# A change to a kernel

A Trainium2 kernel in Tile for eight cores. Each change is traced through the code before it is run; then its result is given, and at the end why.

## The inputs

From the reference program:

~~~python
kernel_name = 'mk_conv_preact_d1_conv_nchw256_988218'
_drawn_inputs = setup_float32
def setup_float32(seed: int = 0):
    np.random.seed(seed)
    _w = jnp.asarray
    def _rec_inputs():
        import jax
        import jax.numpy as jnp
        _gk = jax.random.key(0)
        x = -0.000125 + 0.9999 * jax.random.normal(jax.random.fold_in(_gk, 1), (8, 256, 128, 128), jnp.float32)
        return x
    x = _rec_inputs()
    def _L0_conv_setup():
        import jax, jax.numpy as jnp
        import numpy as np
        B, C, H, W = (8, 256, 128, 128)
        HEADS = 16
        HEADC = C // HEADS
        EPS = 1e-05
        def _layernorm(x, w, b):
            mean = jnp.mean(x, axis=-1, keepdims=True)
            std = jnp.std(x, axis=-1, keepdims=True, ddof=1)
            return (x - mean) / (std + EPS) * w + b
        key = jax.random.key(0)
        k1, k2 = jax.random.split(key)
        x = jax.random.normal(k1, (B, C, H, W), dtype=jnp.float32)
        w_qkv = jax.random.normal(k2, (3 * C, C), dtype=jnp.float32) * (1.0 / np.sqrt(C))
        b_qkv = jnp.zeros((3 * C,), dtype=jnp.float32)
        kln_w = jnp.ones((HEADS, HEADC), dtype=jnp.float32)
        kln_b = jnp.zeros((HEADS, HEADC), dtype=jnp.float32)
        vln_w = jnp.ones((HEADS, HEADC), dtype=jnp.float32)
        vln_b = jnp.zeros((HEADS, HEADC), dtype=jnp.float32)
        return {'x': x, 'w_qkv': w_qkv, 'b_qkv': b_qkv, 'kln_w': kln_w, 'kln_b': kln_b, 'vln_w': vln_w, 'vln_b': vln_b}
    _L0_conv_all = _L0_conv_setup()
    _L0_conv_in = {k: v for k, v in _L0_conv_all.items() if k in ('w_qkv', 'b_qkv', 'kln_w', 'kln_b', 'vln_w', 'vln_b', )}
    del _L0_conv_all
    return {
        "x": x,
        "L0_conv_w_qkv": _L0_conv_in["w_qkv"],
        "L0_conv_b_qkv": _L0_conv_in["b_qkv"],
        "L0_conv_kln_w": _L0_conv_in["kln_w"],
        "L0_conv_kln_b": _L0_conv_in["kln_b"],
        "L0_conv_vln_w": _L0_conv_in["vln_w"],
        "L0_conv_vln_b": _L0_conv_in["vln_b"],
    }
def setup_float32(seed=0):
    import zlib
    import numpy as np
    out = dict(_drawn_inputs(seed))
    spreads = {'L0_conv_b_qkv': (0.0, 0.1),
     'L0_conv_kln_w': (1.0, 0.2),
     'L0_conv_kln_b': (0.0, 0.1),
     'L0_conv_vln_w': (1.0, 0.2),
     'L0_conv_vln_b': (0.0, 0.1)}
    factors = {}
    for name, (base, spread) in spreads.items():
        noise = np.random.default_rng([zlib.crc32(name.encode()), seed]).standard_normal(out[name].shape)
        drawn = base * np.exp(spread * noise) if base else spread * noise
        out[name] = jnp.asarray(drawn.astype(out[name].dtype))
    for name, factor in factors.items():
        out[name] = (out[name] * factor).astype(out[name].dtype)
    return out
def setup_inputs():
    return {k: jnp.asarray(v).astype(jnp.bfloat16) for k, v in setup_float32(0).items()}
~~~

## The kernel

This version passes the check below.

~~~python
import ml_dtypes
import numpy as np
import concourse.bass as bass
from concourse import libnrt, mybir
from concourse.libnrt import get_dma_mask_from_physical
BF = mybir.dt.bfloat16
F32 = mybir.dt.float32
AF = mybir.ActivationFunctionType
ALU = mybir.AluOpType
AX = mybir.AxisListType
ET = mybir.EngineType
B, C, HW = 8, 256, 16384
NCORE = 8
TOK = HW // NCORE
HEADS, D = 16, 16
NS = 8
CT = 512
FREE_INC = 2
NX = 3
LAG = 7
NG = 2
GN_EPS, LN_EPS = 1e-5, 1e-5
def input_shard_spec():
    return {"x": (None, None, ("core_a", "core_b", "hbm"), None)}
def _constants():
    p = np.arange(128)
    dh_d, dh_h = p // 8, p % 8
    ho_h, ho_o = p // 16, p % 16
    same = (dh_h[:, None] == dh_h[None, :]).astype(np.float32)
    rm = np.zeros((16, 16), np.float32)
    rm[:15, :15] = np.eye(15)
    rm[15, :15] = -1
    b = {}
    for side, base in (("q", 0), ("k", 16), ("v", 32)):
        m = np.zeros((3, 128, 128), np.float32)
        for row in range(384):
            h, w = row // 48, row % 48 - base
            if 0 <= w < 16:
                for d in range(16):
                    center = 0.0 if side == "q" else 1 / 16
                    m[row // 128, row % 128, d * 8 + h] = (d == w) - center
        b["P" + side] = m.transpose(1, 0, 2).reshape(128, 384)
    b["mask"] = same
    b["ident"] = np.eye(128, dtype=np.float32)
    esel = (dh_d[:, None] == np.arange(16)[None, :]).astype(np.float32)
    b["esel"] = esel
    eselT = np.zeros((128, 128), np.float32)
    eselT[:16] = esel.T
    b["eselT"] = eselT
    ones2 = np.zeros((128, 128), np.float32)
    ones2[:2] = 1
    b["ones2"] = ones2
    par = np.zeros((128, 2, 128), np.float32)
    for a in range(2):
        for j in range(128):
            par[8 * a + dh_h[j], a, j] = 1
    b["parsel"] = par.reshape(128, 256)
    f = {}
    f["dmask"] = esel
    f["rc"] = same * rm[dh_d][:, dh_d]
    f["rb"] = same * (dh_d[None, :] == 15)
    hsame = (ho_h[:, None] == dh_h[None, :]).astype(np.float32)
    f["rmnat"] = hsame * rm[ho_o][:, dh_d]
    f["e15nat"] = hsame * (dh_d[None, :] == 15)
    f["ident32"] = np.eye(128, dtype=np.float32)
    g = (p[:, None] // 8 == np.arange(16)[None, :]).astype(np.float32)
    f["gm"] = g / (8 * NCORE)
    gT = np.zeros((128, 128), np.float32)
    gT[:16] = g.T
    f["gmT"] = gT
    sel = np.zeros((128, 2), np.float32)
    sel[0, 0] = sel[1, 1] = 1
    f["rowsel"] = sel
    def pack(t):
        at, off = {}, 0
        for n, v in t.items():
            at[n] = (off, off + v.shape[1])
            off += v.shape[1]
        return at, np.concatenate(list(t.values()), axis=1)
    return pack(b), pack(f)
def kernel(tc, ins, outs):
    nc = tc.nc
    out = outs[0]
    x_in, w_in = ins["x"], ins["L0_conv_w_qkv"]
    b_in = ins["L0_conv_b_qkv"]
    V, A, T, G, S = nc.vector, nc.scalar, nc.tensor, nc.gpsimd, nc.sync
    (bat, btab), (fat, ftab) = _constants()
    bdram = nc.inline_tensor(btab.astype(ml_dtypes.bfloat16), name="ctab_b")
    fdram = nc.inline_tensor(ftab.astype(np.float32), name="ctab_f")
    with (
        tc.sbuf_pool(name="main", bufs=1) as mp,
        tc.sbuf_pool(name="work", bufs=2) as wp,
        tc.psum_pool(name="kvps", bufs=2) as kvpp,
        tc.psum_pool(name="gps", bufs=1) as gpp,
        tc.psum_pool(name="ops", bufs=2) as opp,
        tc.psum_pool(name="sps", bufs=1) as spp,
    ):
        xt = [mp.tile([128, 2, TOK], BF, name=f"x{b}") for b in range(B)]
        xn = [mp.tile([128, 2, TOK], BF, name=f"xn{i}") for i in range(NX)]
        NY = 2
        yb = [mp.tile([128, 16, 128], BF, name=f"y{i}") for i in range(NY)]
        slot = [mp.tile([128, 7, CT], BF, name=f"slot{i}") for i in range(NS)]
        gr = [mp.tile([16, 8, 256], BF, name=f"gr{i}") for i in range(NG)]
        gnr = [mp.tile([16, 8, 4], F32, name=f"gnr{i}") for i in range(B)]
        ctb = mp.tile([128, btab.shape[1]], BF, name="ctb")
        ctf = mp.tile([128, ftab.shape[1]], F32, name="ctf")
        wnat = mp.tile([128, 6, 256], BF, name="wnat")
        WT = mp.tile([128, 2, 512], BF, name="WT")
        Wq2 = mp.tile([128, 2, 256], BF, name="Wq2")
        bq2 = mp.tile([128, 2], BF, name="bq2")
        BvT = mp.tile([128, 2, 128], BF, name="BvT")
        biasm = mp.tile([128, 512], BF, name="biasm")
        lnw = mp.tile([16, 4, 16], BF, name="lnw")
        bnat = mp.tile([16, 48], BF, name="bnat")
        vnat = mp.tile([128, 2, 2], BF, name="vnat")
        brow = mp.tile([2, 768], BF, name="brow")
        tok = mp.tile([16, 1], F32, name="tok")
        gneps = mp.tile([16, 1], F32, name="gneps")
        act0 = mp.tile([16, 1], F32, name="act0")
        cb = lambda n: ctb[:, bat[n][0] : bat[n][1]]
        cf = lambda n: ctf[:, fat[n][0] : fat[n][1]]
        pid = S.partition_id()
        xsrc = [x_in[b].rearrange("(a p) h w -> p a (h w)", p=128) for b in range(B)]
        for a in range(2):
            S.dma_start(out=xt[0][:, a, :], in_=xsrc[0][:, a, :])
        A.dma_start(out=wnat[:], in_=w_in[:, :].rearrange("(t p) c -> p t c", p=128))
        A.dma_start(out=ctb[:], in_=bdram[:, :])
        A.dma_start(out=ctf[:], in_=fdram[:, :])
        with nc.allow_non_contiguous_dma(reason="small parameter vectors"):
            for i, n in enumerate(("kln_w", "kln_b")):
                A.dma_start(out=lnw[:, i, :], in_=ins["L0_conv_" + n][:, :])
            A.dma_start(out=bnat[:], in_=b_in[:].rearrange("(h w) -> h w", w=48))
            for i, n in enumerate(("vln_w", "vln_b")):
                A.dma_start(
                    out=vnat[:, :, i],
                    in_=ins["L0_conv_" + n][:, :].rearrange("(a h) o -> (h o) a", a=2),
                )
            A.dma_start(out=brow[:], in_=b_in[:].rearrange("(o n) -> o n", o=1).broadcast_to([2, 768]))
        for b in range(1, B):
            S.dma_start(out=xt[b][:], in_=xsrc[b])
        V.memset(gneps[:], GN_EPS)
        V.memset(tok[:], 0.0)
        A.activation(out=act0[:], in_=gneps[:], func=AF.Sqrt)
        V.memset(biasm[:], 0.0)
        def small(shape, name, dt=F32):
            return spp.tile(shape, dt, name=name, tag="s")
        stS, st2, stb = {}, {}, {}
        def gn_stats(b):
            s6 = wp.tile([128, 2, 4, 6], F32, name="s6")
            mv = wp.tile([128, 2, 2], F32, name="mv")
            for a in range(2):
                for q in range(4):
                    V.bn_stats(out=s6[:, a, q, :], in_=xt[b][:, a, q * 512 : (q + 1) * 512])
                    if q < 3:
                        yield
                V.bn_aggr(out=mv[:, a, :], in_=s6[:, a, :, :])
                if a == 0:
                    yield
            e2 = wp.tile([128, 2, 1], F32, name="e2")
            V.tensor_tensor(out=e2[:], in0=mv[:, :, 0:1], in1=mv[:, :, 0:1], op=ALU.mult)
            V.tensor_tensor(out=mv[:, :, 1:2], in0=mv[:, :, 1:2], in1=e2[:], op=ALU.add)
            yield
            ps = small([16, 4], "psgn")
            T.matmul(ps[:], lhsT=cf("gm"), rhs=mv[:].rearrange("p a s -> p (a s)"), start=True, stop=True)
            yield
            s = wp.tile([16, 4], F32, name="gns")
            V.tensor_copy(out=s[:], in_=ps[:])
            inc = cc.remote_dma_broadcast_einops(gnr[b][:], s[:], remote_sem=cc.sems[b], repeat="R p f -> S p R f")
            cc.wait_inc(cc.sems[b], inc, acquire=[gnr[b][:]])
        def gn_finish(b):
            r = wp.tile([16, 4], F32, name="gnred")
            V.tensor_reduce(out=r[:], in_=gnr[b][:].rearrange("p r f -> p f r"), axis=AX.X, op=ALU.add)
            rv = r[:].rearrange("p (a s) -> p a s", s=2)
            m2 = wp.tile([16, 2, 1], F32, name="gnm2")
            V.tensor_tensor(out=m2[:], in0=rv[:, :, 0:1], in1=rv[:, :, 0:1], op=ALU.mult)
            V.tensor_tensor(out=m2[:], in0=rv[:, :, 1:2], in1=m2[:], op=ALU.subtract)
            st = wp.tile([16, 2, 2], F32, name="gnst")
            A.activation(out=m2[:], in_=m2[:], func=AF.Sqrt, bias=gneps[:])
            if b:
                yield
            V.reciprocal(out=st[:, :, 0:1], in_=m2[:])
            V.scalar_tensor_tensor(
                out=st[:, :, 1:2], in0=rv[:, :, 0:1], scalar=-1.0, in1=st[:, :, 0:1], op0=ALU.mult, op1=ALU.mult
            )
            if b:
                yield
            ps = small([128, 4], "psst")
            T.matmul(ps[:], lhsT=cf("gmT")[0:16, :], rhs=st[:].rearrange("p a s -> p (a s)"), start=True, stop=True)
            if b:
                yield
            sb = wp.tile([128, 2, 2], F32, name="stb")
            V.tensor_copy(out=sb[:].rearrange("p a s -> p (a s)"), in_=ps[:])
            n = 4 if b == 0 else 1
            w = TOK // n
            for q in range(n):
                for a in range(2):
                    V.tensor_scalar(
                        out=xn[b % NX][:, a, q * w : (q + 1) * w],
                        in0=xt[b][:, a, q * w : (q + 1) * w],
                        scalar1=sb[:, a, 0:1],
                        scalar2=sb[:, a, 1:2],
                        op0=ALU.mult,
                        op1=ALU.add,
                    )
                    yield
        def setup_kv_weights():
            for ct in range(2):
                ps = small([128, 2, 2, 128], "psw")
                for si, side in enumerate("kv"):
                    for a in range(2):
                        for rt in range(3):
                            T.matmul(
                                ps[:, si, a, :],
                                lhsT=wnat[:, a * 3 + rt, ct * 128 : (ct + 1) * 128],
                                rhs=cb("P" + side)[:, rt * 128 : (rt + 1) * 128],
                                start=rt == 0,
                                stop=rt == 2,
                            )
                A.activation(out=WT[:, ct, :], in_=ps[:].rearrange("p s a j -> p (s a j)"), func=AF.Copy)
            bc = wp.tile([2, 512], F32, name="bc", bufs=1)
            bs = wp.tile([2, 16], F32, name="bs", bufs=1)
            hi = wp.tile([2, 512], BF, name="bhi", bufs=1)
            lo = wp.tile([2, 512], F32, name="blo", bufs=1)
            bview = brow[:].rearrange("p (h w) -> p h w", w=48)
            for si in range(2):
                src = bview[:, :, 16 * (si + 1) : 16 * (si + 2)]
                V.tensor_reduce(out=bs[:], in_=src, axis=AX.X, op=ALU.add)
                V.tensor_scalar(out=bs[:], in0=bs[:], scalar1=1 / 16, scalar2=None, op0=ALU.mult)
                for a in range(2):
                    V.tensor_tensor(
                        out=bc[:, si * 256 + a * 128 : si * 256 + (a + 1) * 128].rearrange("p (d h) -> p h d", h=8),
                        in0=src[:, a * 8 : (a + 1) * 8, :],
                        in1=bs[:, a * 8 : (a + 1) * 8].rearrange("p (h o) -> p h o", o=1).broadcast_to([2, 8, 16]),
                        op=ALU.subtract,
                    )
            V.tensor_copy(out=hi[:], in_=bc[:])
            V.tensor_tensor(out=lo[:], in0=bc[:], in1=hi[:], op=ALU.subtract)
            V.tensor_scalar(out=lo[:], in0=lo[:], scalar1=cf("rowsel")[0:2, 1:2], scalar2=None, op0=ALU.mult)
            V.scalar_tensor_tensor(
                out=biasm[0:2, :], in0=hi[:], scalar=cf("rowsel")[0:2, 0:1], in1=lo[:], op0=ALU.mult, op1=ALU.add
            )
        def setup_out_weights():
            for a in range(2):
                ps = small([128, 48], "pspar")
                T.matmul(
                    ps[:, 0:32],
                    lhsT=cb("parsel")[0:16, a * 128 : (a + 1) * 128],
                    rhs=lnw[:, 0:2, :].rearrange("p i d -> p (i d)"),
                    start=True,
                    stop=True,
                )
                T.matmul(
                    ps[:, 32:48],
                    lhsT=cb("parsel")[0:16, a * 128 : (a + 1) * 128],
                    rhs=bnat[:, 0:16],
                    start=True,
                    stop=True,
                )
                pm = wp.tile([128, 3, 16], F32, name="pm")
                V.tensor_tensor(
                    out=pm[:],
                    in0=ps[:].rearrange("p (i d) -> p i d", d=16),
                    in1=cf("dmask").rearrange("p (i d) -> p i d", i=1).broadcast_to([128, 3, 16]),
                    op=ALU.mult,
                )
                pc = wp.tile([128, 3], F32, name="pc")
                V.tensor_reduce(out=pc[:], in_=pm[:], axis=AX.X, op=ALU.add)
                ps2 = small([128, 256], "pswq")
                for rt in range(3):
                    T.matmul(
                        ps2[:],
                        lhsT=cb("Pq")[:, rt * 128 : (rt + 1) * 128],
                        rhs=wnat[:, a * 3 + rt, :],
                        start=rt == 0,
                        stop=rt == 2,
                    )
                uv = wp.tile([128, 2, 257], F32, name="uv", bufs=1)
                wq = wp.tile([128, 257], F32, name="wqp", bufs=1)
                V.tensor_scalar(out=wq[:, 0:256], in0=ps2[:], scalar1=1 / HW, scalar2=None, op0=ALU.mult)
                V.tensor_scalar(out=wq[:, 256:257], in0=pc[:, 2:3], scalar1=1 / HW, scalar2=None, op0=ALU.mult)
                for i in range(2):
                    V.tensor_scalar(out=uv[:, i, :], in0=wq[:], scalar1=pc[:, i : i + 1], scalar2=None, op0=ALU.mult)
                ps3 = small([128, 257], "pswq2")
                T.matmul(ps3[:], lhsT=cf("rc"), rhs=uv[:, 0, :], start=True, stop=False)
                T.matmul(ps3[:], lhsT=cf("rb"), rhs=uv[:, 1, :], start=False, stop=True)
                V.tensor_copy(out=Wq2[:, a, :], in_=ps3[:, 0:256])
                V.tensor_copy(out=bq2[:, a : a + 1], in_=ps3[:, 256:257])
                xv = wp.tile([128, 128], F32, name="xv", bufs=1)
                vf = wp.tile([128, 2], F32, name="vf", bufs=1)
                V.tensor_copy(out=vf[:], in_=vnat[:, a, :])
                V.tensor_scalar(out=xv[:], in0=cf("rmnat"), scalar1=vf[:, 0:1], scalar2=None, op0=ALU.mult)
                V.scalar_tensor_tensor(
                    out=xv[:], in0=cf("e15nat"), scalar=vf[:, 1:2], in1=xv[:], op0=ALU.mult, op1=ALU.add
                )
                ps4 = small([128, 128], "psbv")
                T.matmul(ps4[:], lhsT=xv[:], rhs=cf("ident32"), start=True, stop=True)
                V.tensor_copy(out=BvT[:, a, :], in_=ps4[:])
        gtile = {}
        ysq = {}
        def kv_project(j, pr):
            b, g = j // 4, j % 4
            if pr == 0:
                ysq[j] = (yb[j % NY], wp.tile([128, 16, 128], BF, name="sq"))
            y, sq = ysq[j]
            ps = kvpp.tile([128, 2, 512], F32, name="kv")
            for t in range(2):
                at = g * 512 + pr * 256 + t * 128
                T.matmul(ps[:, t, :], lhsT=cb("ones2"), rhs=biasm[:], start=True, stop=False)
                for ct in range(2):
                    T.matmul(
                        ps[:, t, :],
                        lhsT=xn[b % NX][:, ct, at : at + 128],
                        rhs=WT[:, ct, :],
                        start=False,
                        stop=ct == 1,
                    )
            A.activation(
                out=sq[:, pr * 8 : pr * 8 + 8, :],
                in_=ps[:].rearrange("p t (s j) -> p (t s) j", j=128),
                func=AF.Square,
            )
            A.activation(
                out=y[:, pr * 8 : pr * 8 + 8, 0:120],
                in_=ps[:].rearrange("p t (s j) -> p (t s) j", j=128)[:, :, 0:120],
                func=AF.Copy,
            )
        sdev = {}
        def kv_sum(j):
            sq = ysq[j][1]
            t1 = wp.tile([128, 16, 64], BF, name="t1", bufs=1)
            V.tensor_tensor(out=t1[:], in0=sq[:, :, 0:64], in1=sq[:, :, 64:128], op=ALU.add)
            t2 = wp.tile([128, 16, 32], BF, name="t2", bufs=1)
            V.tensor_tensor(out=t2[:], in0=t1[:, :, 0:32], in1=t1[:, :, 32:64], op=ALU.add)
            t3 = wp.tile([128, 16, 16], BF, name="t3", bufs=1)
            V.tensor_tensor(out=t3[:], in0=t2[:, :, 0:16], in1=t2[:, :, 16:32], op=ALU.add)
            ss = wp.tile([128, 16, 8], F32, name="ss")
            V.tensor_tensor(out=ss[:], in0=t3[:, :, 0:8], in1=t3[:, :, 8:16], op=ALU.add)
            sd = wp.tile([128, 16, 8], F32, name="sd")
            A.activation(out=sd[:], in_=ss[:], func=AF.Sqrt, scale=1 / 15)
            sdev[j] = sd
        def kv_scale(j):
            y, sd = ysq[j][0], sdev[j]
            V.tensor_scalar(out=y[:, :, 120:128], in0=sd[:], scalar1=LN_EPS, scalar2=None, op0=ALU.add)
            yv = y[:].rearrange("p (t s a) j -> p t s a j", s=2, a=2)
            pr = wp.tile([128, 4, 2, 8], F32, name="pr")
            rp = wp.tile([128, 4, 2, 8], BF, name="rp")
            V.tensor_tensor(out=pr[:], in0=yv[:, :, 0, :, 120:128], in1=yv[:, :, 1, :, 120:128], op=ALU.mult)
            with nc.allow_low_precision(reason="bf16 operand of the scaling"):
                V.reciprocal(out=rp[:], in_=pr[:])
            for a in range(2):
                ka = y[:].rearrange("p (t s a) (d h) -> p t s a d h", s=2, a=2, h=8)[:, :, 0, a]
                V.tensor_tensor(
                    out=ka,
                    in0=ka,
                    in1=rp[:, :, a, :].rearrange("p t (o h) -> p t o h", o=1).broadcast_to([128, 4, 16, 8]),
                    op=ALU.mult,
                )
        def kv_gram(j):
            b, g, y = j // 4, j % 4, ysq[j][0]
            if g == 0:
                gtile[b] = gpp.tile([128, 2, 128], F32, name="gacc")
            for t in range(4):
                for a in range(2):
                    first = g == 0 and t == 0 and a == 0
                    last = g == 3 and t == 3
                    T.matmul(
                        gtile[b][:, a, :],
                        lhsT=y[:, t * 4 + 2 + a, :],
                        rhs=y[:, t * 4 + a, :],
                        start=first,
                        stop=last,
                        skip_group_check=True,
                    )
        amat = {}
        def g_chain(b):
            mask2 = cb("mask").rearrange("p (o j) -> p o j", o=1).broadcast_to([128, 2, 128])
            gm = wp.tile([128, 2, 128], BF, name="gmk")
            V.tensor_tensor(out=gm[:], in0=gtile[b][:], in1=mask2, op=ALU.mult)
            yield
            ps = small([16, 256], "psge")
            T.matmul(ps[:], lhsT=cb("esel"), rhs=gm[:].rearrange("p a j -> p (a j)"), start=True, stop=True)
            s = wp.tile([16, 256], BF, name="gs")
            A.activation(out=s[:], in_=ps[:], func=AF.Copy)
            r = gr[b % NG]
            inc = cc.remote_dma_broadcast_einops(r[:], s[:], remote_sem=cc.sems[8 + b], repeat="R p f -> S p R f")
            cc.wait_inc(cc.sems[8 + b], inc, acquire=[r[:]])
            yield
            ps = small([128, 256], "psgr")
            for k in range(8):
                T.matmul(ps[:], lhsT=cb("eselT")[0:16, :], rhs=r[:, k, :], start=k == 0, stop=k == 7)
            gf = wp.tile([128, 2, 128], BF, name="gf")
            V.tensor_tensor(out=gf[:], in0=ps[:].rearrange("p (a j) -> p a j", a=2), in1=mask2, op=ALU.mult)
            yield
            ps2 = small([128, 2, 128], "psm")
            for a in range(2):
                T.matmul(ps2[:, a, :], lhsT=gf[:, a, :], rhs=BvT[:, a, :], start=True, stop=True)
            mm = wp.tile([128, 2, 128], BF, name="mm")
            V.tensor_copy(out=mm[:], in_=ps2[:])
            yield
            ps3 = small([128, 2, 2, 128], "psa")
            for a in range(2):
                for ct in range(2):
                    T.matmul(
                        ps3[:, ct, a, :],
                        lhsT=Wq2[:, a, ct * 128 : (ct + 1) * 128],
                        rhs=mm[:, a, :],
                        start=True,
                        stop=True,
                    )
            at = wp.tile([128, 2, 256], BF, name="at")
            A.activation(out=at[:], in_=ps3[:].rearrange("p c a o -> p c (a o)"), func=AF.Copy)
            yield
            ps4 = small([128, 2], "psc")
            for a in range(2):
                T.matmul(ps4[:, a : a + 1], lhsT=mm[:, a, :], rhs=bq2[:, a : a + 1], start=True, stop=True)
            co = wp.tile([128, 2], F32, name="co")
            V.tensor_copy(out=co[:], in_=ps4[:])
            amat[b] = (at, co)
        def out_tile(k):
            b, q = k // 8, k % 8
            a, s0 = q // 4, q % 4 * CT
            at, co = amat[b]
            ps = opp.tile([128, CT], F32, name="po")
            for ct in range(2):
                T.matmul(
                    ps[:],
                    lhsT=at[:, ct, a * 128 : (a + 1) * 128],
                    rhs=xn[b % NX][:, ct, s0 : s0 + CT],
                    start=ct == 0,
                    stop=ct == 1 and k % 2 == 0,
                )
            dst = xt[b][:, a, s0 : s0 + CT]
            if k % 2 == 0:
                V.scalar_tensor_tensor(
                    out=dst, in0=ps[:], scalar=co[:, a : a + 1], in1=dst, op0=ALU.add, op1=ALU.add
                )
            else:
                T.matmul(ps[:], lhsT=cb("ident"), rhs=dst, start=False, stop=True)
                A.activation(out=dst, in_=ps[:], func=AF.Identity, bias=co[:, a : a + 1], scale=1.0)
        stores = []
        def send_chunk(k):
            b, q = k // 8, k % 8
            a, t = q // 4, q % 4
            s = k % NS
            arrive = cc.sems[16 + s]
            free = cc.sems[16 + NS + s]
            src = xt[b][:, a, t * CT : (t + 1) * CT]
            dst = slot[s]
            phys = libnrt.logical_to_physical_core_id
            for arm in tc.SwitchCoreId([ET.Pool], n=128):
                r = arm.logical % 8
                root = phys(arm.logical - r)
                if r == 0:
                    masks = [get_dma_mask_from_physical(phys(arm.logical + i), root) for i in range(1, 8)]
                    if k >= NS:
                        cc.remote_sem_update_broadcast(free, release=[dst[:]])
                        cc.wait_inc(free, FREE_INC, acquire_for_writing=[tok[:]])
                    else:
                        cc.wait_entry_barrier(synchronizes=[])
                    cc.wait_inc(arrive, sum(m.bit_count() for m in masks), acquire=[dst[:]])
                else:
                    if k >= NS:
                        cc.wait_inc(free, FREE_INC, block_collective=True)
                    cc.remote_dma(
                        dst[:, r - 1, :],
                        src,
                        remote_sem=arrive,
                        pid=root % 8,
                        routing_id=arm.pa.rid,
                        dma_engine_mask=get_dma_mask_from_physical(arm.pa.phys, root),
                    )
            orow = out[b, a * 128 : (a + 1) * 128].rearrange("c (r t h) w -> c r t (h w)", r=8, t=4)
            one = S.dma_start(out=orow[:, 0, t, :], in_=src, cond=(pid == 0))
            if k >= 2:
                tc.add_manual_dep(
                    one.ins,
                    stores[k - 2],
                    mybir.DependencyInfo(mybir.DependencyClass.Sync, mybir.DependencyReason.DATA),
                    reason="two chunks in the queue",
                )
            two = S.dma_start(out=orow[:, 1:8, t, :], in_=dst[:], cond=(pid == 0))
            stores.append(two.ins.name)
        shared = [t[:] for t in (*slot, *gr, *gnr)]
        with (
            tc.manual_schedule(engines={ET.PE, ET.Activation, ET.DVE, ET.Pool, ET.SP}),
            tc.collective(replica_groups=[list(range(8))], shared_outs=shared, sems=16 + 2 * NS) as cc,
        ):
            def run(*gens):
                for gen in gens:
                    for _ in gen:
                        pass
            run(gn_stats(0))
            setup_kv_weights()
            run(gn_finish(0))
            N = 4 * B
            stats, chain, finish = None, None, None
            def adv(gen, n=1):
                for _ in range(n):
                    if gen is not None:
                        next(gen, None)
            stats = gn_stats(1)
            for j in range(N + LAG):
                b, g = j // 4, j % 4
                k = j - LAG
                if j == 1:
                    setup_out_weights()
                if g == 0 and 0 < b and b + 1 < B:
                    stats = gn_stats(b + 1)
                if g == 2 and b + 1 < B:
                    run(stats)
                    finish = gn_finish(b + 1)
                if k >= 0:
                    out_tile(2 * k)
                if j < N:
                    kv_project(j, 0)
                if 0 < j <= N:
                    kv_sum(j - 1)
                if g == 2:
                    adv(chain)
                if g in (0, 1):
                    adv(stats, 2)
                if j < N:
                    kv_project(j, 1)
                if 0 < j <= N:
                    kv_scale(j - 1)
                if g == 2:
                    adv(chain)
                if k >= 0:
                    out_tile(2 * k + 1)
                if 0 < j <= N:
                    kv_gram(j - 1)
                if g == 0 and 0 < b <= B:
                    chain = g_chain(b - 1)
                    adv(chain, 2)
                elif g == 2:
                    adv(chain, 2)
                if g in (0, 1):
                    adv(stats, 2)
                if g in (2, 3):
                    adv(finish, 3)
                    if g == 3 and finish is not None:
                        run(finish)
                if k >= 0:
                    send_chunk(2 * k)
                    send_chunk(2 * k + 1)
~~~

## The check

Each version is built for the chip and then run in the instruction-level simulator with its race detector on. The run must end, and the outputs must be finite and agree with the reference within bounds. A version can fail by a data race, a semaphore race, a deadlock, NaN or inf, wrong values, a read of memory that it has not written, or a refusal by the build. The simulator fills memory that was never written with NaN and refuses most reads of bytes that still belong to an earlier tile. Tile gives a tile its slot at its first write; tiles of one tag take their slots in the order in which the code first writes them, while other ready work may be reordered; a deadlock over slots is found when the kernel is built.

## Change 1, to the kernel above

~~~diff
--- before.py
+++ after.py
@@ -97,7 +97,7 @@
     ):
         xt = [mp.tile([128, 2, TOK], BF, name=f"x{b}") for b in range(B)]
         xn = [mp.tile([128, 2, TOK], BF, name=f"xn{i}") for i in range(NX)]
-        NY = 2
+        NY = 3
         yb = [mp.tile([128, 16, 128], BF, name=f"y{i}") for i in range(NY)]
         slot = [mp.tile([128, 7, CT], BF, name=f"slot{i}") for i in range(NS)]
         gr = [mp.tile([16, 8, 256], BF, name=f"gr{i}") for i in range(NG)]
@@ -174,6 +174,7 @@
             m2 = wp.tile([16, 2, 1], F32, name="gnm2")
             V.tensor_tensor(out=m2[:], in0=rv[:, :, 0:1], in1=rv[:, :, 0:1], op=ALU.mult)
             V.tensor_tensor(out=m2[:], in0=rv[:, :, 1:2], in1=m2[:], op=ALU.subtract)
+            V.tensor_scalar(out=m2[:], in0=m2[:], scalar1=0.0, scalar2=None, op0=ALU.max)
             st = wp.tile([16, 2, 2], F32, name="gnst")
             A.activation(out=m2[:], in_=m2[:], func=AF.Sqrt, bias=gneps[:])
             if b:
@@ -217,10 +218,10 @@
                                 stop=rt == 2,
                             )
                 A.activation(out=WT[:, ct, :], in_=ps[:].rearrange("p s a j -> p (s a j)"), func=AF.Copy)
-            bc = wp.tile([2, 512], F32, name="bc", bufs=1)
+            bc = scratch[0:2, 0:512]
             bs = wp.tile([2, 16], F32, name="bs", bufs=1)
             hi = wp.tile([2, 512], BF, name="bhi", bufs=1)
-            lo = wp.tile([2, 512], F32, name="blo", bufs=1)
+            lo = scratch[0:2, 512:1024]
             bview = brow[:].rearrange("p (h w) -> p h w", w=48)
             for si in range(2):
                 src = bview[:, :, 16 * (si + 1) : 16 * (si + 2)]
@@ -233,12 +234,13 @@
                         in1=bs[:, a * 8 : (a + 1) * 8].rearrange("p (h o) -> p h o", o=1).broadcast_to([2, 8, 16]),
                         op=ALU.subtract,
                     )
-            V.tensor_copy(out=hi[:], in_=bc[:])
-            V.tensor_tensor(out=lo[:], in0=bc[:], in1=hi[:], op=ALU.subtract)
-            V.tensor_scalar(out=lo[:], in0=lo[:], scalar1=cf("rowsel")[0:2, 1:2], scalar2=None, op0=ALU.mult)
+            V.tensor_copy(out=hi[:], in_=bc)
+            V.tensor_tensor(out=lo, in0=bc, in1=hi[:], op=ALU.subtract)
+            V.tensor_scalar(out=lo, in0=lo, scalar1=cf("rowsel")[0:2, 1:2], scalar2=None, op0=ALU.mult)
             V.scalar_tensor_tensor(
-                out=biasm[0:2, :], in0=hi[:], scalar=cf("rowsel")[0:2, 0:1], in1=lo[:], op0=ALU.mult, op1=ALU.add
+                out=biasm[0:2, :], in0=hi[:], scalar=cf("rowsel")[0:2, 0:1], in1=lo, op0=ALU.mult, op1=ALU.add
             )
+        scratch = xn[2][:].rearrange("p a t -> p (a t)").bitcast(F32)
         def setup_out_weights():
             for a in range(2):
                 ps = small([128, 48], "pspar")
@@ -274,26 +276,26 @@
                         start=rt == 0,
                         stop=rt == 2,
                     )
-                uv = wp.tile([128, 2, 257], F32, name="uv", bufs=1)
-                wq = wp.tile([128, 257], F32, name="wqp", bufs=1)
+                uv = scratch[:, 0:514].rearrange("p (i c) -> p i c", i=2)
+                wq = scratch[:, 520:777]
                 V.tensor_scalar(out=wq[:, 0:256], in0=ps2[:], scalar1=1 / HW, scalar2=None, op0=ALU.mult)
                 V.tensor_scalar(out=wq[:, 256:257], in0=pc[:, 2:3], scalar1=1 / HW, scalar2=None, op0=ALU.mult)
                 for i in range(2):
-                    V.tensor_scalar(out=uv[:, i, :], in0=wq[:], scalar1=pc[:, i : i + 1], scalar2=None, op0=ALU.mult)
+                    V.tensor_scalar(out=uv[:, i, :], in0=wq, scalar1=pc[:, i : i + 1], scalar2=None, op0=ALU.mult)
                 ps3 = small([128, 257], "pswq2")
                 T.matmul(ps3[:], lhsT=cf("rc"), rhs=uv[:, 0, :], start=True, stop=False)
                 T.matmul(ps3[:], lhsT=cf("rb"), rhs=uv[:, 1, :], start=False, stop=True)
                 V.tensor_copy(out=Wq2[:, a, :], in_=ps3[:, 0:256])
                 V.tensor_copy(out=bq2[:, a : a + 1], in_=ps3[:, 256:257])
-                xv = wp.tile([128, 128], F32, name="xv", bufs=1)
+                xv = scratch[:, 784:912]
                 vf = wp.tile([128, 2], F32, name="vf", bufs=1)
                 V.tensor_copy(out=vf[:], in_=vnat[:, a, :])
-                V.tensor_scalar(out=xv[:], in0=cf("rmnat"), scalar1=vf[:, 0:1], scalar2=None, op0=ALU.mult)
+                V.tensor_scalar(out=xv, in0=cf("rmnat"), scalar1=vf[:, 0:1], scalar2=None, op0=ALU.mult)
                 V.scalar_tensor_tensor(
-                    out=xv[:], in0=cf("e15nat"), scalar=vf[:, 1:2], in1=xv[:], op0=ALU.mult, op1=ALU.add
+                    out=xv, in0=cf("e15nat"), scalar=vf[:, 1:2], in1=xv, op0=ALU.mult, op1=ALU.add
                 )
                 ps4 = small([128, 128], "psbv")
-                T.matmul(ps4[:], lhsT=xv[:], rhs=cf("ident32"), start=True, stop=True)
+                T.matmul(ps4[:], lhsT=xv, rhs=cf("ident32"), start=True, stop=True)
                 V.tensor_copy(out=BvT[:, a, :], in_=ps4[:])
         gtile = {}
         ysq = {}
@@ -489,57 +491,66 @@
                 for gen in gens:
                     for _ in gen:
                         pass
+            N = 4 * B
+            events = {}
+            def at(j, p, gen, n=1):
+                events.setdefault((j, p), []).append((gen, n))
+            def ev(j, p):
+                for gen, n in events.get((j, p), ()):
+                    for _ in range(n):
+                        next(gen, None)
             run(gn_stats(0))
             setup_kv_weights()
             run(gn_finish(0))
-            N = 4 * B
-            stats, chain, finish = None, None, None
-            def adv(gen, n=1):
-                for _ in range(n):
-                    if gen is not None:
-                        next(gen, None)
-            stats = gn_stats(1)
-            for j in range(N + LAG):
-                b, g = j // 4, j % 4
-                k = j - LAG
+            for b in range(B):
+                J = 4 * b
+                ch = g_chain(b)
+                at(J + 4, 3, ch)
+                at(J + 5, 0, ch)
+                for p in ((5, 2), (5, 3), (6, 0), (6, 0)) if b == 0 else ((6, 0), (6, 1), (6, 2), (6, 3)):
+                    at(J + p[0], p[1], ch)
+                if b + 1 < B:
+                    st = gn_stats(b + 1)
+                    if b == 0:
+                        plan = [(0, 1, 2), (0, 2, 2), (0, 3, 2), (1, 0, 2), (1, 1, 1), (1, 2, 1), (1, 3, 1)]
+                    else:
+                        plan = [(-1, 1, 1), (-1, 2, 1), (-1, 3, 1), (0, 1, 1), (0, 2, 1), (0, 3, 1)]
+                        plan += [(1, 0, 1), (1, 1, 1), (1, 2, 1), (1, 3, 1), (2, 0, 1)]
+                    for dj, p, n in plan:
+                        at(J + dj, p, st, n)
+                    fin = gn_finish(b + 1)
+                    for p, n in ((0, 1), (1, 2), (2, 1), (3, 2)):
+                        at(J + 3, p, fin, n)
+            nxt = 0
+            def emit_out(j):
+                nonlocal nxt
+                if nxt < 8 * B and j >= nxt // 8 * 4 + (6 if nxt < 8 else LAG):
+                    out_tile(nxt)
+                    nxt += 1
+                    return [nxt - 1]
+                return []
+            j = 0
+            while nxt < 8 * B:
                 if j == 1:
                     setup_out_weights()
-                if g == 0 and 0 < b and b + 1 < B:
-                    stats = gn_stats(b + 1)
-                if g == 2 and b + 1 < B:
-                    run(stats)
-                    finish = gn_finish(b + 1)
-                if k >= 0:
-                    out_tile(2 * k)
                 if j < N:
                     kv_project(j, 0)
                 if 0 < j <= N:
                     kv_sum(j - 1)
-                if g == 2:
-                    adv(chain)
-                if g in (0, 1):
-                    adv(stats, 2)
+                if 2 <= j < N + 2 and j % 4 != 1:
+                    kv_gram(j - 2)
+                ev(j, 0)
+                made = emit_out(j)
+                ev(j, 1)
                 if j < N:
                     kv_project(j, 1)
                 if 0 < j <= N:
                     kv_scale(j - 1)
-                if g == 2:
-                    adv(chain)
-                if k >= 0:
-                    out_tile(2 * k + 1)
-                if 0 < j <= N:
+                ev(j, 2)
+                made += emit_out(j)
+                if j % 4 == 0 and 0 < j <= N:
                     kv_gram(j - 1)
-                if g == 0 and 0 < b <= B:
-                    chain = g_chain(b - 1)
-                    adv(chain, 2)
-                elif g == 2:
-                    adv(chain, 2)
-                if g in (0, 1):
-                    adv(stats, 2)
-                if g in (2, 3):
-                    adv(finish, 3)
-                    if g == 3 and finish is not None:
-                        run(finish)
-                if k >= 0:
-                    send_chunk(2 * k)
-                    send_chunk(2 * k + 1)
+                ev(j, 3)
+                for k in made:
+                    send_chunk(k)
+                j += 1
~~~

### Trace

1. Hunks in order.
   - NY 2→3: a third y buffer, and `yb[j % NY]` changes.
   - `V.tensor_scalar(... ALU.max)` on `m2` in `gn_finish`.
   - `bc` and `lo` become views of `scratch`; their `work` tags disappear.
   - `scratch` is `xn[2]` bitcast to F32, [128, 2048].
   - `uv`, `wq` and `xv` become views of `scratch`.
   - The driver is replaced by an event table `events[(j, p)]`. It places `gn_stats`, `gn_finish` and `g_chain` steps, moves `kv_gram` to j-2 (j-1 at batch ends), and issues out tiles through `emit_out`, batch 0 from j = 6.
   - PSUM tag "s" (bufs=1), `gacc` (bufs=1) and `xn`, `gr`, `amat` meet new orders.

2. Space. One y buffer adds 16·128·2 = 4096 B per partition. Removed are bc 2048, lo 2048, uv 2056, wq 1028 and xv 512, or 7692 B before padding. The total shrinks.

3. Names. `setup_kv_weights` reads `scratch`, which is assigned after the def but before the call, so the closure finds it. The driver's `at` and `b` live in `kernel`; `out_tile`, `kv_project` and `g_chain` bind their own `at`. `nonlocal nxt` finds `nxt = 0` in `kernel`.

4. Is scratch written before it is read, and free when `xn[2]` is needed? `bc` is filled for both sides and both a, all 512 columns, before `hi`. `lo` is written whole. uv spans 0..513, wq 520..776 and xv 784..911, all disjoint, and each is written before its matmul. F32 offsets are multiples of 4 bytes. The first real writer of `xn[2]` is `gn_finish(2)`, at J=4, j=7; `setup_out_weights` runs at j=1. Tile tracks the overlap inside the one tile `xn[2]`, so this is settled.

5. The max has an SBUF input and output on VectorE, in place with the same shape; variance is only clipped at 0 before eps. Legal.

6. y with three buffers. `kv_gram(m)` runs at j=m+2 when m%4≠3, because j%4==1 is skipped; for m%4==3 it runs at j=m+1 through `if j % 4 == 0`. Trips: m=0 at 2, 1 at 3, 2 and 3 at 4, 4 at 6, ..., 30 and 31 at 32. `kv_project(j)` reuses the buffer of y(j-3), whose gram was emitted at j-1 at the latest. `kv_scale(m)` at m+1 precedes both forms of gram. `sq` has two slots, and `kv_sum(j-1)` comes before project(j+1). All consistent.

7. `gacc`. `gtile[b]` is first written at j=4b+2. The chain's first step, reading `gtile[b-1]`, is at (4b, 3), after `kv_gram(4b-1)`. One slot suffices.

8. Chain length. `g_chain` has five yields, so six nexts finish it. b=0: (4,3), (5,0), (5,2), (5,3), (6,0), (6,0); `amat[0]` is set in `ev(6, 0)`, and `emit_out(6)` follows it. b>0: the last next is at (J+6,3), and outs start at J+7. Fine.

9. `xn` reuse. Outs of batch b run 4b+7..4b+10 (batch 0: 6..9); `gn_finish(b+3)` writes the same buffer at 4b+11. `amat` has two slots; batch b+2's `at` comes at 4b+14. No clash.

10. Tag "s", bufs=1: does any "s" tile stay unread across a yield while another is first written? In `g_chain` every "s" tile is written and read before its yield. In `gn_stats` there is a yield between `T.matmul(ps[:], lhsT=cb...` (in fact `lhsT=cf("gm")`) and `V.tensor_copy(out=s[:], in_=ps[:])`. In `gn_finish`, for b≠0, likewise.

11. Counting `gn_stats`: four yields for a=0 (three q, one aggr), three for a=1, and one after e2, making eight. Next 9 is the psgn matmul; next 10 is the copy.
    - b=0 plan: eight by (1,0), matmul at (1,1), copy at (1,2). Between them are only `kv_project(1, 1)` and `kv_scale(0)`. No "s" tile.
    - b≥1 plan, single nexts: 8th (J+1,1), 9th (J+1,2), 10th (J+1,3).
    - Chains of b≥1 step at (J+5,0) then (J+6,·), so for b≥2 nothing falls between the 9th and 10th.

12. b=1 (J=4) meets chain(0), which steps at (5,2) and (5,3). Chain(0) was registered in the b=0 pass, so it stands first in each list.
    - (5,2): chain step 3 writes psgr and reads it into `gf`; then stats(2) next 9 writes psgn. The slot now belongs to psgn.
    - (5,3): chain step 4 runs `ps2 = small([128, 2, 128], "psm")` with its matmuls, then `V.tensor_copy(out=mm[:], in_=ps2[:])`. Only after that does stats(2) next 10 issue `V.tensor_copy(out=s[:], in_=ps[:])`, psgn's only reader.

    Between them `emit_out(5)` emits nothing (5 < 6), and j%4==1 emits no gram.

13. Does something break that ring? psm's first matmul needs the single "s" slot, released only after the psgn copy. On DVE the psgn copy is behind the `mm` copy, which needs psm. `tc.manual_schedule(engines={ET.PE, ET.Activation, ET.DVE, ET.Pool, ET.SP})` names both PE and DVE, so by its name the written order holds on them. The Trainium skill gives VectorE a strict FIFO queue, so the chip would not lift the later copy ahead. The ring is PE psm → slot → DVE psgn copy → DVE mm copy → psm. Were the scheduler free to hoist the ready psgn copy, the ring would open; the printed line argues against that.

14. `gn_finish`: matmul at (J+3,1), copy at (J+3,2). Other events there are bn_stats steps only, and no small tile comes between. `gr[b % 2]`: chain b+1's psge matmul follows chain b's psgr reads on PE, so a sender of chain b+2 has all peers past that point.

15. Weighing. Scratch, y, gacc and xn close on their lines. The single-slot PSUM tag at j=5 closes a cycle in the written order, the same on every core and every run, and it should be met when the build assigns slots. Forecast: a deadlock over tag "s" between psgn of `gn_stats(2)` and psm of `g_chain(0)`.

Verdict before the run: it deadlocks (chance of passing: 8 in 100).

### Result

The version deadlocked.

~~~text
concourse.bass_interp.DeadlockException: Deadlock detected!
Tile psm_632 (needed by I-633, InstMatmult from kernel.py::398) is waiting for a slot of tag 's' of pool 'sps' (bufs=1); all of that tag's slots are held by psgn_630.
If the tiles on a line above must be live at the same time, raise bufs= for their tag or give some of them another tag.
Core 0, ins I-634, InstMatmult from kernel.py::398 deadlocked waiting for instruction I-633, InstMatmult from kernel.py::398 to start in instruction I-634
Core 0, ins I-636, InstTensorCopy from kernel.py::400 deadlocked waiting for instruction I-634, InstMatmult from kernel.py::398 to complete in instruction I-636
Core 0, ins I-636, InstTensorCopy from kernel.py::400 deadlocked waiting for instruction I-633, InstMatmult from kernel.py::398 to complete in instruction I-636
Core 0, ins I-638, InstTensorCopy from kernel.py::167 deadlocked waiting for instruction I-636, InstTensorCopy from kernel.py::400 to start in instruction I-638
Core 0, ins I-639, InstRemoteDMABroadcastHostgenTriggerAnt from kernel.py::168 deadlocked waiting for instruction I-638, InstTensorCopy from kernel.py::167 to complete in instruction I-639
Core 0, ins I-640, InstRemoteWaitInc from kernel.py::169 deadlocked waiting for instruction I-639, InstRemoteDMABroadcastHostgenTriggerAnt from kernel.py::168 to complete in instruction I-640
Core 0, ins I-643, InstMatmult from kernel.py::310 deadlocked waiting for instruction I-634, InstMatmult from kernel.py::398 to start in instruction I-643
Core 0, ins I-644, InstMatmult from kernel.py::312 deadlocked waiting for instruction I-643, InstMatmult from kernel.py::310 to start in instruction I-644
Core 0, ins I-645, InstMatmult from kernel.py::312 deadlocked waiting for instruction I-644, InstMatmult from kernel.py::312 to start in instruction I-645
Core 0, ins I-646, InstMatmult from kernel.py::310 deadlocked wait
~~~

## Trying a fix

Steps 12 and 13 hold the fault: psm_632, from line 398, lacks the slot held by psgn_630, whose copy I-638 stands behind I-636, the mm copy. Stats nexts 9 and 10 must run without a chain step between, so both go to (J+1, 2).

~~~diff
--- before.py
+++ after.py
@@ -516,5 +516,5 @@
                     else:
                         plan = [(-1, 1, 1), (-1, 2, 1), (-1, 3, 1), (0, 1, 1), (0, 2, 1), (0, 3, 1)]
-                        plan += [(1, 0, 1), (1, 1, 1), (1, 2, 1), (1, 3, 1), (2, 0, 1)]
+                        plan += [(1, 0, 1), (1, 1, 1), (1, 2, 2)]
                     for dj, p, n in plan:
                         at(J + dj, p, st, n)
~~~

The b≥1 plan then totals 3+3+1+1+2 = 10 nexts, exactly what gn_stats needs. At (5, 2) psgr is read into gf, psgn is written and copied out, and psm follows at (5, 3). The gn_finish tile spans (J+3, 1) to (J+3, 2) with no other small tile between. No space, buffer or semaphore total changes; the broadcast only moves one point earlier. A fault hidden behind the deadlock remains the main risk, though the y, gacc, gr and xn orders recount cleanly. Chance of passing: 88 in 100.

The patched version passed the check.

The pass confirms that bringing matmul and copy of `psgn` together at (J+1, 2) ends the wait, and no second fault showed; the patched version was not run on a chip. The patch cures the fault. It gives up the gap of one event point in which other work stood between that matmul and its copy for b≥1. Keeping nexts 9 and 10 apart and moving chain(0)'s step at (5, 3) would be another place.

## Why change 1 failed

The deciding rule, one slot freed only after its last reader, comes from the message and the code; the written order that `manual_schedule` keeps on DVE stops the reader from going first.

The kernel before change 1 has the same yield. There, eight advances at g 0 and 1 are followed by `run(stats)` at g == 2, which issues matmul and copy back to back.

On a chip. The build stops while the instructions are being ordered, so no program exists and nothing reaches a chip.

The trace in hindsight. The forecast was right. Steps 10 to 13 decided it: the yield inside `gn_stats`, the count of eight nexts before the matmul, the order of registration at (5,2) and (5,3), and the ring through the DVE order. The result settles step 13's doubt: the scheduler did not hoist the ready copy. The failing run could not test the steps that close `scratch`, y, `amat`, `gacc`, `xn` and `gr`; the patched version leaves those lines alone and passed with them.

To carry over. When a change reorders code that shares a tag under a manual schedule, list what now stands between each tile's first write and its last read. If a new tile of that tag is first written there while all the tag's slots are held, check whether the read that would free a slot stands behind work that needs the new tile. If it does, the order cannot run.
